# A change to a kernel

A Trainium2 kernel in Tile for eight cores. Each change is traced through the code before it is run; then its result is given, and at the end why.

## The inputs

The reference program's inputs, by name, type and shape, before any split over the cores:

~~~text
x: bfloat16 [8, 256, 64, 64]
L0_conv_w_q: bfloat16 [256, 256]
L0_conv_w_kv: bfloat16 [512, 256]
L0_conv_w_sr: bfloat16 [256, 256, 4, 4]
L0_conv_norm_g: bfloat16 [256]
L0_conv_norm_b: bfloat16 [256]
L0_conv_w_out: bfloat16 [256, 256]
L0_conv_gamma_s: bfloat16 [1]
L1_conv_w_qkv: bfloat16 [768, 256]
L1_conv_w_dw: bfloat16 [768, 1, 5, 5]
L1_conv_w_pw: bfloat16 [96, 8, 8]
L1_conv_w_proj: bfloat16 [256, 512]
L1_conv_bn_gamma: bfloat16 [256]
L1_conv_bn_beta: bfloat16 [256]
L1_conv_bn_mean: bfloat16 [256]
L1_conv_bn_var: bfloat16 [256]
~~~

## The kernel

This version passes the check below. Parts that the changes do not touch are left out, as marked.

~~~python
from contextlib import ExitStack
import concourse.bass as bass
from concourse import mybir
from concourse.libnrt import CoreAddress
from concourse.replica_groups import get_dma_mask_from_physical, logical_to_physical_core_id
BF = mybir.dt.bfloat16
F32 = mybir.dt.float32
A = mybir.AluOpType
AF = mybir.ActivationFunctionType
AX = mybir.AxisListType
N_CORES = 8
HEADS = 8
# ... lines 13 to 16 left out
PADW = 68
# ... lines 18 to 20 left out
class Kernel:
    def __init__(self, tc, ins, outs, es):
        self.tc, self.nc, self.ins, self.out, self.es = tc, tc.nc, ins, outs[0], es
        self.const = es.enter_context(tc.sbuf_pool(name="const", bufs=1))
        self.ps = es.enter_context(tc.psum_pool(name="ps", bufs=2))
        self.turn = 0
    def P(self, dt=F32, tag=None):
        n = 512 if dt == F32 else 1024
        if tag is None:
            tag = "MS"[self.turn % 2]
            self.turn += 1
        return self.ps.tile([128, 2, n], dt, tag=tag, name="P" + tag)
    def transpose_weight(self, src, n_ot, n_ct, dst, copy):
        nc = self.nc
        todo = [(ct, ot) for ct in range(n_ct) for ot in range(n_ot)]
        flat = dst.rearrange("p a b -> p (a b)")
        for s in range(0, len(todo), 16):
            part = todo[s : s + 16]
            p = self.P(BF)
            pf = p[:].rearrange("p a b -> p (a b)")
            for n, (ct, ot) in enumerate(part):
                nc.tensor.transpose(
                    pf[:, n * 128 : (n + 1) * 128], src(ot, ct), self.ident[:]
                )
            copy(flat[:, s * 128 : (s + len(part)) * 128], pf[:, : len(part) * 128])
    def attention_safe(self):
        nc, x, qp, att = self.nc, self.x, self.qp, self.att
        kT, vv, wqT, woT, wzT = self.kT, self.vv, self.wqT, self.woT, self.wzT
        ones, oh, mx, ident = self.ones, self.oh, self.mx, self.ident
        V, S, G, T = nc.vector, nc.scalar, nc.gpsimd, nc.tensor
        for ib in range(8):
            sl = slice(512 * ib, 512 * ib + 512)
# ... lines 53 to 59 left out
            for c in range(4):
                m = mx[c % 2]
                for pr in range(2):
                    pm = self.P(tag="S")
# ... lines 64 to 73 left out
                    V.tensor_reduce(
                        m[:].rearrange("p (a r) -> p a r", r=32)[:, 2 * pr : 2 * pr + 2, 0:2],
                        pm[:].rearrange("p a (g j) -> p a g j", g=2),
# ... lines 77 to 79 left out
                T.transpose(pnm[:, 0, 128 * c : 128 * c + 128], m[:], ident[:])
            nm = att.tile([128, 512], BF, name="nm")
            V.tensor_scalar(nm[:], pnm[:, 0, 0:512], -1.0, None, A.mult)
            ao = att.tile([128, 2, 512], BF, name="ao")
            for g in range(2):
                pav = self.P(tag="M")
                for jb in range(2):
                    for pr in range(2):
                        pst = self.P(tag="S")
                        for a2 in range(2):
                            a = 2 * pr + a2
                            r = slice(32 * a, 32 * a + 32)
                            T.matmul(pst[:, a2], lhsT=kT[r, g, 128 * jb : 128 * jb + 128], rhs=q[r, g], start=True, stop=False)
                        for a2 in range(2):
                            a = 2 * pr + a2
                            r = slice(32 * a, 32 * a + 32)
                            T.matmul(pst[:, a2], lhsT=oh[r, g], rhs=nm[r], start=False, stop=True)
                        e = att.tile([128, 2, 512], BF, name="e", bufs=4)
                        S.activation(e[:], pst[:], AF.Exp)
                        for a2 in range(2):
                            a = 2 * pr + a2
                            r = slice(32 * a, 32 * a + 32)
                            h = 4 * g + a
                            T.matmul(pav[r, 0], lhsT=vv[:, jb, 32 * h : 32 * h + 32], rhs=e[:, a2], start=(jb == 0), stop=(jb == 1), skip_group_check=True)
                            T.matmul(pav[r, 1], lhsT=ones[:], rhs=e[:, a2], start=(jb == 0), stop=(jb == 1), skip_group_check=True)
                rc = att.tile([128, 512], F32, name="rc")
                S.activation(rc[:], pav[:, 1], AF.Ln)
                S.activation(rc[:], rc[:], AF.Exp, scale=-1.0)
                V.tensor_tensor(ao[:, g], pav[:, 0], rc[:], A.mult)
            po = self.P(tag="M")
            for m in range(2):
# ... lines 111 to 127 stand in the diff
        nc, x, qp, att = self.nc, self.x, self.qp, self.att
        kT, vv, wqT, woT = self.kT, self.vv, self.wqT, self.woT
        V, S, G, T = nc.vector, nc.scalar, nc.gpsimd, nc.tensor
        const, ones = self.const, self.ones
        qmx = const.tile([128, 8, 2], F32, name="qmx")
        kmx = const.tile([128, 2], F32, name="kmx")
        V.tensor_reduce(kmx[:], kT[:], axis=AX.X, op=A.max, apply_absolute_value=True)
        qs, es, aos, pavs = {}, {}, {}, {}
        def proj_q(ib):
            sl = slice(512 * ib, 512 * ib + 512)
            pq = self.P(tag="M")
            for g in range(2):
                for ct in range(2):
                    T.matmul(pq[:, g], lhsT=wqT[:, ct, g * 128 : (g + 1) * 128], rhs=x[:, ct, sl], start=(ct == 0), stop=(ct == 1))
            q = qs[ib] = att.tile([128, 2, 512], BF, name="q")
            V.tensor_copy(q[:], pq[:])
            V.tensor_reduce(qmx[:, ib], q[:], axis=AX.X, op=A.max, apply_absolute_value=True)
        def sim(n):
            ib, g, jb = n // 4, n // 2 % 2, n % 2
            q = qs[ib]
            pst = [self.P(tag="S"), self.P(tag="S")]
            for a in range(4):
                r = slice(32 * a, 32 * a + 32)
                T.matmul(pst[a // 2][:, a % 2], lhsT=kT[r, g, 128 * jb : 128 * jb + 128], rhs=q[r, g], start=True, stop=True)
            es[n] = []
            for h in range(2):
                e = att.tile([128, 2, 512], BF, name="e", bufs=4)
                S.activation(e[:], pst[h][:], AF.Exp)
                es[n].append(e)
        def av(n):
            ib, g, jb = n // 4, n // 2 % 2, n % 2
            if jb == 0:
                pavs[0] = self.P(tag="M")
            if n % 4 == 0:
                aos[ib] = att.tile([128, 2, 512], BF, name="ao")
            pav = pavs[0]
            for w in range(2):
                for a in range(4):
                    r = slice(32 * a, 32 * a + 32)
                    h = 4 * g + a
                    T.matmul(pav[r, w], lhsT=ones[:] if w else vv[:, jb, 32 * h : 32 * h + 32], rhs=es[n][a // 2][:, a % 2], start=(jb == 0), stop=(jb == 1), skip_group_check=True)
            del es[n]
            if jb == 1:
                rc = att.tile([128, 512], F32, name="rc")
                S.activation(rc[:], pav[:, 1], AF.Ln)
                S.activation(rc[:], rc[:], AF.Exp, scale=-1.0)
                V.tensor_tensor(aos[ib][:, g], pav[:, 0], rc[:], A.mult)
        def out(ib):
            sl = slice(512 * ib, 512 * ib + 512)
            po = self.P(tag="M")
            for m in range(2):
                for g in range(2):
                    T.matmul(po[:, m], lhsT=woT[:, g, m * 128 : (m + 1) * 128], rhs=aos[ib][:, g], start=(g == 0), stop=(g == 1))
            V.tensor_tensor(x[:, :, sl], po[:], x[:, :, sl], A.add)
        def flag():
            qm = const.tile([128, 2], F32, name="qm")
            V.tensor_reduce(qm[:], qmx[:].rearrange("p b g -> p g b"), axis=AX.X, op=A.max)
            V.tensor_tensor(qm[:], qm[:], kmx[:], A.mult)
            pb = self.P(tag="M")
            T.matmul(pb[0:1, 0, 0:128], lhsT=qm[:, 0:1], rhs=self.ident32[:], start=True, stop=True)
            T.matmul(pb[0:1, 1, 0:128], lhsT=qm[:, 1:2], rhs=self.ident32[:], start=True, stop=True)
            hb = const.tile([1, 2, 4], F32, name="hb")
            V.tensor_reduce(hb[:], pb[0:1, :, 0:128].rearrange("p g (a c) -> p g a c", c=32), axis=AX.X, op=A.add)
            ok = const.tile([1, 8], F32, name="ok")
            V.tensor_scalar(ok[:], hb[:].rearrange("p g a -> p (g a)"), LOGIT_CAP, None, A.is_le)
            oks = const.tile([1, 1], F32, name="oks")
            V.tensor_reduce(oks[:], ok[:], axis=AX.X, op=A.min)
            flg = const.tile([1, 1], mybir.dt.int32, name="flg")
            V.tensor_scalar(flg[:], oks[:], -1.0, 1.0, A.mult, A.add)
# ... lines 197 to 203 stand in the diff
                proj_q(ib + 1)
                if ib == 6:
                    flg = flag()
# ... lines 207 to 224 stand in the diff
        for arm in tc.SwitchCoreId([mybir.EngineType.Pool], n=128):
            rank = arm.logical % N_CORES
            dst = logical_to_physical_core_id(arm.logical - rank, arm.node_id_4)
            if rank != 0:
                mask = get_dma_mask_from_physical(int(arm) % 128, dst)
                peer = CoreAddress.from_physical(dst)
                for m in range(2):
                    cc.remote_dma(
                        ya[rank - 1, m], y[:, m], remote_sem=cc.sems[k],
                        pid=peer.pnc, routing_id=peer.rid, dma_engine_mask=mask,
                    )
            elif k == 0:
                cc.wait_entry_barrier(synchronizes=[y_[:] for y_ in self.yas])
    def land(self, cc, k, ya, outv):
        tc, nc = self.tc, self.nc
        for arm in tc.SwitchCoreId([mybir.EngineType.Pool], n=128):
            rank = arm.logical % N_CORES
            if rank == 0:
                base, n = arm.logical, 0
                for r in range(1, N_CORES):
                    src = logical_to_physical_core_id(base + r, arm.node_id_4)
                    n += bin(get_dma_mask_from_physical(src, int(arm) % 128)).count("1")
                cc.wait_inc(cc.sems[k], 2 * n, acquire=[ya[:]])
    def store(self, ya, outv):
        tc, nc = self.tc, self.nc
        for arm in tc.SwitchCoreId([mybir.EngineType.SP], n=128):
            if arm.logical % N_CORES == 0:
                nc.sync.dma_start(out=outv.rearrange("b m p n -> (b m p) n"), in_=ya[:].rearrange("b m p n -> (b m p) n"))
    def build(self):
        tc, nc, ins = self.tc, self.nc, self.ins
        const = self.const
        V, S, G, T = nc.vector, nc.scalar, nc.gpsimd, nc.tensor
        S.preload_act_table_set("natural_log_exp_and_others")
        x = const.tile([128, 2, 4096], BF, name="x")
        xin = ins["x"].rearrange("b (t p) h w -> p t (b h w)", p=128)
        pro_es = ExitStack()
        pro = pro_es.enter_context(tc.sbuf_pool(name="pro", bufs=1))
# ... lines 262 to 272 left out
        wp_n = pro.tile([128, 2, 512], BF, name="wp_n")
        nc.scalar.dma_start(out=wp_n[:], in_=ins["L1_conv_w_proj"].rearrange("(t p) c -> p t c", p=128))
        wz_n = pro.tile([128, 6, 256], BF, name="wz_n")
        dw = pro.tile([128, 6, 25], BF, name="dw")
# ... lines 277 to 280 left out
        for y in range(3):
            for u in range(2):
                t = 2 * y + u
                nc.gpsimd.dma_start(out=wz_n[:, t], in_=wz_in[y, u])
                nc.gpsimd.dma_start(out=dw[:, t], in_=dw_in[y, u])
                nc.gpsimd.dma_start(out=pw[:, t], in_=pw_in[y, u])
        vecs = {}
        small = pro.tile([128, 7, 2], BF, name="small")
        for n, k in enumerate(["L0_conv_norm_g", "L0_conv_norm_b", "L1_conv_bn_gamma", "L1_conv_bn_beta", "L1_conv_bn_mean", "L1_conv_bn_var"]):
            nc.scalar.dma_start(out=small[:, n], in_=ins[k].rearrange("(t p) -> p t", p=128))
        nc.scalar.dma_start(out=small[:, 6, 0:1], in_=ins["L0_conv_gamma_s"].rearrange("(p o) -> p o", o=1).broadcast_to([128, 1]))
        smf = const.tile([128, 7, 2], F32, name="smf")
        V.tensor_copy(smf[:, 0:6], small[:, 0:6])
        V.tensor_copy(smf[:, 6, 0:1], small[:, 6, 0:1])
        ident = const.tile([128, 128], BF, name="ident")
        self.ident = ident
        G.memset(ident[:], 0.0)
        G.affine_select(out=ident[:], in_=ident[:], compare_op=A.not_equal, fill=1.0, base=0, pattern=[[-1, 128]], channel_multiplier=1)
        mask8 = const.tile([128, 16, 8], BF, name="mask8")
        G.memset(mask8[:], 1.0)
        G.affine_select(out=mask8[:], in_=mask8[:], compare_op=A.is_ge, fill=0.0, base=0, pattern=[[-8, 16], [0, 8]], channel_multiplier=1)
        G.affine_select(out=mask8[:], in_=mask8[:], compare_op=A.is_ge, fill=0.0, base=7, pattern=[[8, 16], [0, 8]], channel_multiplier=-1)
        mask8f = mask8[:].rearrange("p a b -> p (a b)")
        ident32 = const.tile([128, 128], F32, name="ident32")
        self.ident32 = ident32
        V.tensor_copy(ident32[:], ident[:])
        ones = const.tile([128, 32], BF, name="ones")
        G.memset(ones[:], 1.0)
        oh = const.tile([128, 2, 128], BF, name="oh")
        G.memset(oh[:], 0.0)
        for a in range(4):
            for g in range(2):
                G.affine_select(out=oh[:, g], in_=oh[:, g], compare_op=A.not_equal, fill=1.0, base=-(32 * a + g), pattern=[[0, 128]], channel_multiplier=1)
        fold = const.tile([128, 4, 32], BF, name="fold")
# ... lines 315 to 332 stand in the diff
        V.tensor_scalar(tmp[:], smf[:, 5], BN_EPS, None, A.add)
        S.activation(tmp[:], tmp[:], AF.Ln)
        S.activation(tmp[:], tmp[:], AF.Exp, scale=-0.5)
        V.tensor_tensor(inv[:], smf[:, 2], tmp[:], A.mult)
        V.tensor_tensor(bnb[:], smf[:, 4], inv[:], A.mult)
        V.tensor_tensor(bnb[:], smf[:, 3], bnb[:], A.subtract)
        for t in range(2):
            V.tensor_scalar(wp_n[:, t], wp_n[:, t], inv[:, t : t + 1], None, A.mult)
            V.tensor_scalar(wo_n[:, t], wo_n[:, t], smf[:, 6, 0:1], None, A.mult)
        vcopy = lambda o, i: V.tensor_copy(o, i)
        scopy = lambda o, i: S.copy(o, i)
        wsrT = pro.tile([128, 32, 256], BF, name="wsrT")
        wsr_v = wsr_n[:].rearrange("p t (k c s) -> p t k s c", k=2, s=16)
        self.transpose_weight(lambda ot, k: wsr_v[:, ot, k // 16, k % 16], 2, 32, wsrT[:], vcopy)
        wqT = const.tile([128, 2, 256], BF, name="wqT")
        self.transpose_weight(lambda ot, ct: wq_n[:, ot, ct * 128 : (ct + 1) * 128], 2, 2, wqT[:], scopy)
        wkvT = const.tile([128, 2, 512], BF, name="wkvT")
        self.transpose_weight(lambda ot, ct: wkv_n[:, ot, ct * 128 : (ct + 1) * 128], 4, 2, wkvT[:], scopy)
        woT = const.tile([128, 2, 256], BF, name="woT")
# ... lines 352 to 360 stand in the diff
            pw[:].unsqueeze(2).broadcast_to([128, 6, 16, 8]),
            mask8[:].unsqueeze(1).broadcast_to([128, 6, 16, 8]),
            A.mult,
        )
        pbd = self.P(BF)
        pbf = pbd[:].rearrange("p a b -> p (a b)")
        for t in range(6):
            T.transpose(pbf[:, t * 128 : (t + 1) * 128], bd[:, t], ident[:])
        bt = pro.tile([128, 6, 32], BF, name="bt")
        for i in range(4):
            V.tensor_copy(
# ... lines 372 to 384 stand in the diff
        for m in range(2):
            for k in range(32):
                ct, tap = k // 16, k % 16
                T.matmul(
                    psr[:, m, 0:256],
                    lhsT=wsrT[:, k, 128 * m : 128 * m + 128],
                    rhs=xs[:, ct, :, tap // 4, :, tap % 4],
                    start=(k == 0),
                    stop=(k == 31),
                )
        xrb = pro.tile([128, 2, 256], BF, name="xrb")
        S.copy(xrb[:], psr[:, :, 0:256])
        avg = pro.tile([128, 128], BF, name="avg")
        V.memset(avg[:], 1.0 / 256.0)
        pst_ = self.P()
        for m in range(2):
            T.matmul(pst_[:, 0, 0:256], lhsT=avg[:], rhs=xrb[:, m], start=(m == 0), stop=(m == 1))
        mu = pro.tile([128, 256], F32, name="mu")
        S.copy(mu[:], pst_[:, 0, 0:256])
        xc = pro.tile([128, 2, 256], F32, name="xc")
        V.tensor_tensor(xc[:], psr[:, :, 0:256], mu[:].unsqueeze(1).broadcast_to([128, 2, 256]), A.subtract)
        sq = pro.tile([128, 2, 256], BF, name="sq")
        V.tensor_tensor(sq[:], xc[:], xc[:], A.mult)
        for m in range(2):
            T.matmul(pst_[:, 1, 0:256], lhsT=avg[:], rhs=sq[:, m], start=(m == 0), stop=(m == 1))
        rs = pro.tile([128, 256], F32, name="rs")
        S.activation(rs[:], pst_[:, 1, 0:256], AF.Ln, bias=eps_t[:, 1:2])
        S.activation(rs[:], rs[:], AF.Exp, scale=-0.5)
        V.tensor_tensor(xc[:], xc[:], rs[:].unsqueeze(1).broadcast_to([128, 2, 256]), A.mult)
        for m in range(2):
            V.tensor_scalar(xrT[:, m], xc[:, m], smf[:, 0, m : m + 1], smf[:, 1, m : m + 1], A.mult, A.add)
        kT = const.tile([128, 2, 256], BF, name="kT")
        vv = const.tile([128, 2, 256], BF, name="vv")
        pk = self.P()
        for g in range(2):
            for ct in range(2):
                T.matmul(pk[:, g, 0:256], lhsT=wkvT[:, ct, g * 128 : (g + 1) * 128], rhs=xrT[:, ct], start=(ct == 0), stop=(ct == 1))
        V.tensor_scalar(kT[:], pk[:, :, 0:256], D ** -0.5, None, A.mult)
        pv = self.P()
        for jb in range(2):
            for ct in range(2):
                T.matmul(pv[:, jb, 0:256], lhsT=xrT[:, ct, jb * 128 : (jb + 1) * 128], rhs=wkvT[:, ct, 256:512], start=(ct == 0), stop=(ct == 1))
        V.tensor_copy(vv[:], pv[:, :, 0:256])
        pro_es.close()
        self.x, self.xin, self.qp = x, xin, qp
        self.kT, self.vv, self.wqT, self.woT, self.wzT = kT, vv, wqT, woT, wzT
        self.ones, self.oh, self.mx = ones, oh, mx
        att_es = ExitStack()
        self.att = att_es.enter_context(tc.sbuf_pool(name="att", bufs=2))
        bad = self.attention_fast()
        with tc.If(bad != 0):
            for t in range(2):
                nc.sync.dma_start(out=x[:, t], in_=xin[:, t])
            self.attention_safe()
# ... lines 439 to 620 stand in the diff
def kernel(tc, ins, outs):
    with ExitStack() as es:
        Kernel(tc, ins, outs, es).build()
~~~

## The check

Each version is built for the chip and then run in the instruction-level simulator with its race detector on. The run must end, and the outputs must be finite and agree with the reference within bounds. A version can fail by a data race, a semaphore race, a deadlock, NaN or inf, wrong values, a read of memory that it has not written, or a refusal by the build. The simulator fills memory that was never written with NaN and refuses most reads of bytes that still belong to an earlier tile. Tile gives a tile its slot at its first write; tiles of one tag take their slots in the order in which the code first writes them, while other ready work may be reordered; a deadlock over slots is found when the kernel is built.

## Change 1, to the kernel above

~~~diff
--- before.py
+++ after.py
@@ -111,17 +111,28 @@
                 for g in range(2):
                     T.matmul(po[:, m], lhsT=woT[:, g, m * 128 : (m + 1) * 128], rhs=ao[:, g], start=(g == 0), stop=(g == 1))
             V.tensor_tensor(x[:, :, sl], po[:], x[:, :, sl], A.add)
-            for t2 in range(3):
-                self.qkv(ib, t2, S.copy)
-    def qkv(self, ib, t2, copy):
+            if ib % 2 == 1:
+                for s2 in range(6):
+                    self.qkv(ib // 2, s2, S.copy)
+    def qkv(self, c, s2, copy):
         T, x, qp, wzT = self.nc.tensor, self.x, self.qp, self.wzT
-        sl = slice(512 * ib, 512 * ib + 512)
+        xr = x[:].rearrange("p t (h r w) -> p t h r w", r=2, w=64)
         pz = self.P(tag="M")
-        for t in (2 * t2, 2 * t2 + 1):
+        for k in range(2):
+            s = 2 * s2 + k
             for ct in range(2):
-                T.matmul(pz[:, t % 2], lhsT=wzT[:, ct, t * 128 : (t + 1) * 128], rhs=x[:, ct, sl], start=(ct == 0), stop=(ct == 1))
+                for blk in range(2):
+                    for par in range(2):
+                        o = 256 * (s // 4) + 32 * (2 * (s % 4) + blk)
+                        at = 64 * blk + 32 * par
+                        T.matmul(
+                            pz[at : at + 32, k],
+                            lhsT=wzT[:, ct, o : o + 32],
+                            rhs=xr[:, ct, 8 * c : 8 * c + 8, par],
+                            start=(ct == 0), stop=(ct == 1), skip_group_check=True,
+                        )
         copy(
-            qp[:, 2 * t2 : 2 * t2 + 2, 2 + 8 * ib : 10 + 8 * ib, 2:66],
+            qp[:, 2 * s2 : 2 * s2 + 2, 1 + 8 * c : 9 + 8 * c, 2:66],
             pz[:].rearrange("p t (h w) -> p t h w", w=64),
         )
     def attention_fast(self):
@@ -197,7 +208,7 @@
             return flg
         proj_q(0)
         sim(0)
-        flg = None
+        flg, todo = None, []
         for n in range(32):
             ib, s = n // 4, n % 4
             if s == 2 and ib < 7:
@@ -207,18 +218,16 @@
             if n < 31:
                 sim(n + 1)
             av(n)
-            if s == 0 and ib >= 2:
-                self.qkv(ib - 2, 2, V.tensor_copy)
             if s == 1 and ib >= 1:
                 out(ib - 1)
-            if s == 2 and ib >= 1:
-                self.qkv(ib - 1, 0, V.tensor_copy)
-            if s == 3 and ib >= 1:
-                self.qkv(ib - 1, 1, V.tensor_copy)
-        self.qkv(6, 2, V.tensor_copy)
+            elif todo:
+                self.qkv(*todo.pop(0), V.tensor_copy)
+            if s == 1 and ib >= 1 and ib % 2 == 0:
+                todo += [(ib // 2 - 1, s2) for s2 in range(6)]
         out(7)
-        for t2 in range(3):
-            self.qkv(7, t2, S.copy if t2 == 1 else V.tensor_copy)
+        todo += [(3, s2) for s2 in range(6)]
+        for k, t in enumerate(todo):
+            self.qkv(*t, S.copy if k % 2 else V.tensor_copy)
         return nc.values_load(flg[:], min_val=0, max_val=1)
     def send(self, cc, k, y, ya):
         tc = self.tc
@@ -315,18 +324,32 @@
         G.memset(fold[:], 0.0)
         for a in range(-3, 4):
             G.affine_select(out=fold[:], in_=fold[:], compare_op=A.not_equal, fill=1.0, base=32 * a, pattern=[[-32, 4], [-1, 32]], channel_multiplier=1)
+        fold32 = const.tile([128, 2, 2, 32], F32, name="fold32")
+        for par in range(2):
+            V.tensor_copy(fold32[:, :, par], ident[:].rearrange("p (b r c) -> p b r c", b=2, r=2)[:, :, 0])
+        foldx = const.tile([128, 2, 2, 32], F32, name="foldx")
+        for par in range(2):
+            V.tensor_copy(foldx[:, :, par], ident[:].rearrange("p (b r c) -> p b r c", b=2, r=2)[:, :, 1])
+        V.tensor_tensor(fold32[:], fold32[:], foldx[:], A.add)
+        m8 = const.tile([128, 32], BF, name="m8")
+        for i in range(4):
+            V.tensor_copy(m8[32 * i : 32 * i + 32], mask8f[32 * i : 32 * i + 32, 32 * i : 32 * i + 32])
+        ex = const.tile([128, 16, 8], BF, name="ex")
+        G.memset(ex[:], 0.0)
+        for t in range(4):
+            G.affine_select(out=ex[:], in_=ex[:], compare_op=A.not_equal, fill=1.0, base=-32 * t, pattern=[[-1, 16], [0, 8]], channel_multiplier=1)
+        exf = ex[:].rearrange("p a b -> p (a b)")
         eps_t = const.tile([128, 2], F32, name="eps_t")
         V.memset(eps_t[:, 0:1], ATT_EPS)
         V.memset(eps_t[:, 1:2], SR_EPS)
         mx = [const.tile([128, 128], BF, name=f"mx{i}") for i in range(2)]
         for m in mx:
             V.memset(m[:], 0.0)
-        qp = const.tile([128, 6, PADW, PADW], BF, name="qp")
-        for t in range(6):
-            G.memset(qp[:, t, 0:2], 0.0)
-            G.memset(qp[:, t, 66:68], 0.0)
-            G.memset(qp[:, t, 2:66, 0:2], 0.0)
-            G.memset(qp[:, t, 2:66, 66:68], 0.0)
+        qp = const.tile([128, 12, 34, PADW], BF, name="qp")
+        G.memset(qp[:, :, 0], 0.0)
+        G.memset(qp[:, :, 33], 0.0)
+        G.memset(qp[:, :, 1:33, 0:2], 0.0)
+        G.memset(qp[:, :, 1:33, 66:68], 0.0)
         inv = const.tile([128, 2], F32, name="inv")
         bnb = const.tile([128, 2], F32, name="bnb")
         tmp = const.tile([128, 2], F32, name="tmp")
@@ -352,9 +375,16 @@
         self.transpose_weight(lambda ot, ct: wo_n[:, ot, ct * 128 : (ct + 1) * 128], 2, 2, woT[:], scopy)
         wzT = const.tile([128, 2, 768], BF, name="wzT")
         self.transpose_weight(lambda ot, ct: wz_n[:, ot, ct * 128 : (ct + 1) * 128], 6, 2, wzT[:], scopy)
-        wpT = const.tile([128, 4, 256], BF, name="wpT")
-        self.transpose_weight(lambda ot, ct: wp_n[:, ot, ct * 128 : (ct + 1) * 128], 2, 4, wpT[:], scopy)
-        wc = const.tile([128, 6, 25, 32], BF, name="wc")
+        wp2 = pro.tile([128, 2, 4, 2, 2, 32], BF, name="wp2")
+        for t in range(2):
+            for par in range(2):
+                V.tensor_copy(wp2[:, t, :, :, par], wp_n[:, t, 0:256].rearrange("p (a b c) -> p a b c", a=4, b=2))
+        wp2f = wp2[:].rearrange("p t a b d c -> p t (a b d c)")
+        wpR = const.tile([128, 4, 256], BF, name="wpR")
+        self.transpose_weight(lambda ot, ct: wp2f[:, ot, ct * 128 : (ct + 1) * 128], 2, 4, wpR[:], scopy)
+        wpA = const.tile([128, 2, 256], BF, name="wpA")
+        self.transpose_weight(lambda ot, ct: wp_n[:, ot, 256 + ct * 128 : 256 + (ct + 1) * 128], 2, 2, wpA[:], scopy)
+        wc = const.tile([128, 12, 3, 5, 64], BF, name="wc")
         bd = pro.tile([128, 6, 128], BF, name="bd")
         V.tensor_tensor(
             bd[:].rearrange("p t (g i) -> p t g i", i=8),
@@ -372,13 +402,35 @@
                 bt[32 * i : 32 * i + 32],
                 pbf[32 * i : 32 * i + 32, : 6 * 128].rearrange("p (t k) -> p t k", t=6)[:, :, 32 * i : 32 * i + 32],
             )
-        for t in range(6):
-            G.tensor_tensor(
-                wc[:, t],
-                bt[:, t].unsqueeze(1).broadcast_to([128, 25, 32]),
-                dw[:, t].unsqueeze(2).broadcast_to([128, 25, 32]),
-                A.mult,
-            )
+        perm = pro.tile([128, 2, 2, 2, 2, 32], BF, name="perm")
+        V.memset(perm[:], 0.0)
+        for hi in range(2):
+            V.tensor_copy(perm[:, :, hi, :, hi], ident[:].rearrange("p (q b c) -> p q b c", q=2, b=2))
+        dwp = pro.tile([128, 6, 35], BF, name="dwp")
+        V.memset(dwp[:], 0.0)
+        V.tensor_copy(dwp[:, :, 5:30], dw[:])
+        b2 = pro.tile([128, 6, 2, 32], BF, name="b2")
+        dw6 = pro.tile([128, 6, 2, 30], BF, name="dw6")
+        pw2 = self.P()
+        pd2 = self.P()
+        for q in range(2):
+            for hi in range(2):
+                pm_ = perm[:, q, hi].rearrange("p a b c -> p (a b c)")
+                T.matmul(pw2[:, q, 0:192], lhsT=pm_, rhs=bt[:].rearrange("p t c -> p (t c)"), start=(hi == 0), stop=(hi == 1))
+                T.matmul(pd2[:, q, 0:180], lhsT=pm_, rhs=dwp[:, :, 5 * hi : 5 * hi + 30], start=(hi == 0), stop=(hi == 1))
+        for q in range(2):
+            V.tensor_copy(b2[:, :, q], pw2[:, q, 0:192].rearrange("p (t c) -> p t c", t=6))
+            V.tensor_copy(dw6[:, :, q], pd2[:, q, 0:180].rearrange("p (t c) -> p t c", t=6))
+        b2f = b2[:].rearrange("p t q c -> p (t q) c")
+        d6f = dw6[:].rearrange("p t q (k c) -> p (t q) k c", c=5)
+        for dp in range(3):
+            for ho in range(2):
+                G.tensor_tensor(
+                    wc[:, :, dp, :, 32 * ho : 32 * ho + 32],
+                    b2f.unsqueeze(2).broadcast_to([128, 12, 5, 32]),
+                    d6f[:, :, 2 * dp + 1 - ho].unsqueeze(3).broadcast_to([128, 12, 5, 32]),
+                    A.mult,
+                )
         xs = x[:].rearrange("p t (h a w b) -> p t h a w b", h=16, a=4, b=4)
         xrT = pro.tile([128, 2, 256], BF, name="xrT")
         psr = self.P()
@@ -439,182 +491,248 @@
         att_es.close()
         l1 = self.es.enter_context(tc.sbuf_pool(name="l1", bufs=1))
         rot = self.es.enter_context(tc.sbuf_pool(name="rot", bufs=2))
-        kvr = l1.tile([128, 2, 132], F32, name="kvr")
+        rq = l1.tile([128, 4, 4, 512], BF, name="rq")
+        aq = l1.tile([128, 8, 2, 512], BF, name="aq")
+        mask16 = mask8[:, :, 0]
+        kvm = l1.tile([128, 4, 2, 2, 32], BF, name="kvm")
+        V.memset(kvm[:], 0.0)
+        ksr = l1.tile([128, 4], F32, name="ksr")
+        pkv, kvts = {}, {}
+        def raw_t(n):
+            pr, h = n // 2, n % 2
+            pt = self.P(BF, tag="M")
+            for y in range(2):
+                for k in range(8):
+                    rp = 1 + 16 * h + 2 * k
+                    T.transpose(pt[:, y, 128 * k : 128 * k + 128], qp[:, 4 + 4 * y + pr, rp : rp + 2, 2:66], ident[:])
+            kvt = kvts[n] = rot.tile([128, 2, 1024], BF, name="kvt")
+            V.tensor_scalar(kvt[:, 0], pt[:, 0], 0.0, None, A.max)
+            S.copy(kvt[:, 1], pt[:, 1])
+        def raw_mm(n):
+            pr, h = n // 2, n % 2
+            if h == 0:
+                pkv[pr] = self.P(tag="S")
+            p, kvt = pkv[pr], kvts.pop(n)
+            for k in range(8):
+                cs = slice(128 * k, 128 * k + 128)
+                st, sp = n % 2 == 0 and k == 0, n % 2 == 1 and k == 7
+                T.matmul(p[:, 0, 0:128], lhsT=kvt[:, 1, cs], rhs=kvt[:, 0, cs], start=st, stop=sp)
+                T.matmul(p[:, 1, 0:1], lhsT=kvt[:, 0, cs], rhs=ones[:, 0:1], start=st, stop=sp)
+            if h == 1:
+                for blk in range(2):
+                    for par in range(2):
+                        at = 64 * blk + 32 * par
+                        r_ = slice(at, at + 32)
+                        V.tensor_tensor(
+                            kvm[r_, pr, blk],
+                            p[r_, 0, at : at + 32].unsqueeze(1).broadcast_to([32, 2, 32]),
+                            m8[r_].unsqueeze(1).broadcast_to([32, 2, 32]),
+                            A.mult,
+                        )
+                V.tensor_copy(ksr[:, pr : pr + 1], p[:, 1, 0:1])
+        raw_t(0)
+        for n in range(8):
+            if n < 7:
+                raw_t(n + 1)
+            raw_mm(n)
+        for pr in range(4):
+            V.tensor_scalar(
+                rq[:, pr].rearrange("p c (h w) -> p (c h) w", w=64), qp[:, pr, 1:33, 2:66], 0.0, None, A.max
+            )
+        dnr = l1.tile([128, 4, 2, 16], BF, name="dnr")
+        wmr = l1.tile([128, 4, 256], BF, name="wmr")
+        foldf = fold32[:].rearrange("p a b c -> p (a b c)")
+        def raw_weights():
+            pks = self.P(tag="M")
+            T.matmul(pks[:, 0, 0:4], lhsT=foldf, rhs=ksr[:], start=True, stop=True)
+            ks = l1.tile([128, 4], F32, name="ksr2")
+            V.tensor_copy(ks[:], pks[:, 0, 0:4])
+            for pr in range(4):
+                V.tensor_scalar(dnr[:, pr], mask16.unsqueeze(1).broadcast_to([128, 2, 16]), ks[:, pr : pr + 1], None, A.mult)
+            pm = self.P(tag="M")
+            pmf = pm[:].rearrange("p a (b n) -> p (a b) n", n=256)
+            for pr in range(4):
+                T.matmul(pmf[:, pr], lhsT=kvm[:, pr].rearrange("p a b c -> p (a b c)"), rhs=wpR[:, pr], start=True, stop=True)
+            V.tensor_copy(wmr[:], pmf)
+        def den(q, dn):
+            pd = self.P(tag="M")
+            for n in range(8):
+                t = slice(32 * (n % 4), 32 * (n % 4) + 32)
+                T.matmul(pd[t, n // 4], lhsT=dn(n).rearrange("p a b -> p (a b)"), rhs=q(n), start=True, stop=True, skip_group_check=True)
+            l = rot.tile([128, 2, 512], F32, name="l")
+            S.activation(l[:], pd[:], AF.Ln, bias=eps_t[:, 0:1])
+            rd = rot.tile([128, 2, 512], BF, name="rd")
+            S.activation(rd[:], l[:], AF.Exp, scale=-1.0)
+            return rd
+        def scale_q(q, rd, h):
+            pe = [self.P(tag="M"), self.P(tag="M")]
+            for k in range(4):
+                t = slice(32 * k, 32 * k + 32)
+                T.matmul(pe[k // 2][:, k % 2], lhsT=exf[t], rhs=rd[t, h], start=True, stop=True)
+            for k in range(4):
+                V.tensor_tensor(q(4 * h + k), pe[k // 2][:, k % 2], q(4 * h + k), A.mult)
+        def raw_den(r):
+            q = lambda n: rq[:, n % 4, 2 * r + n // 4]
+            return q, den(q, lambda n: dnr[:, n % 4])
+        ksp = l1.tile([128, 8, 2], F32, name="ksp")
         kva = l1.tile([128, 2, 32], F32, name="kva")
-        V.memset(kvr[:], 0.0)
-        V.memset(kva[:], 0.0)
-        rq = l1.tile([128, 2, 4096], BF, name="rq")
-        for u in range(2):
-            for r in range(4):
-                G.tensor_scalar(
-                    rq[:, u, 1024 * r : 1024 * r + 1024].rearrange("p (h w) -> p h w", w=64),
-                    qp[:, u, 2 + 16 * r : 18 + 16 * r, 2:66], 0.0, None, A.max,
+        def conv(s, r):
+            p = self.P(tag="S")
+            for dp in range(3):
+                for dx in range(5):
+                    for a in range(2):
+                        for c in range(2):
+                            rp = 16 * r + 8 * c + dp
+                            k_ = slice(64 * a, 64 * a + 64)
+                            T.matmul(
+                                p[64 * c : 64 * c + 64, a],
+                                lhsT=wc[k_, s, dp, dx],
+                                rhs=qp[k_, s, rp : rp + 8, dx : dx + 64],
+                                start=(dp == 0 and dx == 0),
+                                stop=(dp == 2 and dx == 4),
+                                skip_group_check=True,
+                            )
+            return p
+        kts, vts = {}, {}
+        def conv_k(pr, r):
+            p = conv(4 + pr, r)
+            kc = rot.tile([128, 2, 512], BF, name="kc")
+            for a in range(2):
+                S.activation(kc[:, a], p[:, a], AF.Relu, accum_out=ksp[:, 2 * pr + a, r : r + 1])
+            kt = kts[pr, r] = rot.tile([128, 16, 2, 32], BF, name=f"kt{r}")
+            for a in range(2):
+                V.transpose(kt[:, :, a], kc[:, a].rearrange("p (b c) -> p b c", c=32))
+        def conv_v(pr, r):
+            p = conv(8 + pr, r)
+            vc = rot.tile([128, 2, 512], BF, name="vc")
+            S.copy(vc[:], p[:])
+            vt = vts[pr, r] = rot.tile([128, 16, 2, 32], BF, name=f"vt{r}")
+            for a in range(2):
+                V.transpose(vt[:, :, a], vc[:, a].rearrange("p (b c) -> p b c", c=32))
+        def conv_q(pr, r):
+            p = conv(pr, r)
+            S.activation(aq[:, 2 * pr : 2 * pr + 2, r], p[:], AF.Relu)
+        def agg_kv(pr):
+            pka = self.P(tag="M")
+            o = 64 * (pr % 2)
+            for r in range(2):
+                kt, vt = kts.pop((pr, r)), vts.pop((pr, r))
+                for pb in range(16):
+                    T.matmul(
+                        pka[o : o + 64, 0, 0:64],
+                        lhsT=vt[:, pb].rearrange("p a c -> p (a c)"),
+                        rhs=kt[:, pb].rearrange("p a c -> p (a c)"),
+                        start=(r == 0 and pb == 0), stop=(r == 1 and pb == 15),
+                    )
+            for a in range(2):
+                at = o + 32 * a
+                V.tensor_copy(kva[at : at + 32, pr // 2], pka[at : at + 32, 0, 32 * a : 32 * a + 32])
+        kam = l1.tile([128, 2, 4, 32], BF, name="kam")
+        wma = l1.tile([128, 8, 256], BF, name="wma")
+        dna = l1.tile([128, 8, 2, 16], BF, name="dna")
+        fold4 = l1.tile([128, 128], F32, name="fold4")
+        V.tensor_copy(fold4[:], fold[:].rearrange("p a b -> p (a b)"))
+        def agg_weights():
+            for u in range(2):
+                V.tensor_tensor(
+                    kam[:, u],
+                    kva[:, u].unsqueeze(1).broadcast_to([128, 4, 32]),
+                    m8[:].unsqueeze(1).broadcast_to([128, 4, 32]),
+                    A.mult,
                 )
-        qf = qp[:].rearrange("p t h w -> p t (h w)")
-        for u in range(2):
-            for c0 in range(0, 34, 8):
-                n = min(8, 34 - c0)
-                kvt = rot.tile([128, 2, 1024], BF, name="kvt")
-                pt = self.P(BF)
-                for y in range(2):
-                    for c in range(n):
-                        at = 2 * PADW + 128 * (c0 + c)
-                        T.transpose(pt[:, y, 128 * c : 128 * c + 128], qf[:, 2 + 2 * y + u, at : at + 128], ident[:])
-                V.tensor_scalar(kvt[:, 0, : 128 * n], pt[:, 0, : 128 * n], 0.0, None, A.max)
-                V.tensor_copy(kvt[:, 1, : 128 * n], pt[:, 1, : 128 * n])
-                pkv = self.P()
-                for c in range(n):
-                    cs = slice(128 * c, 128 * c + 128)
-                    T.matmul(pkv[:, 0, 0:128], lhsT=kvt[:, 1, cs], rhs=kvt[:, 0, cs], start=(c == 0), stop=(c == n - 1))
-                    T.matmul(pkv[:, 1, 0:1], lhsT=kvt[:, 0, cs], rhs=ones[:, 0:1], start=(c == 0), stop=(c == n - 1))
-                V.tensor_tensor(kvr[:, u, 0:128], pkv[:, 0, 0:128], kvr[:, u, 0:128], A.add)
-                V.tensor_tensor(kvr[:, u, 128:129], pkv[:, 1, 0:1], kvr[:, u, 128:129], A.add)
-        aq = l1.tile([128, 2, 4, 2, 512], BF, name="aq")
-        ksp = l1.tile([128, 2, 4, 2], F32, name="ksp")
-        def conv(t, r, sink):
-            pcs = [self.P(), self.P()]
-            for tap in range(25):
-                dy, dx = tap // 5, tap % 5
-                for i in range(4):
-                    for j in range(4):
-                        row = 32 * r + 8 * j + dy
-                        T.matmul(
-                            pcs[i // 2][32 * j : 32 * j + 32, i % 2],
-                            lhsT=wc[32 * i : 32 * i + 32, t, tap],
-                            rhs=qp[32 * i : 32 * i + 32, t, row : row + 8, dx : dx + 64],
-                            start=(tap == 0),
-                            stop=(tap == 24),
-                            skip_group_check=True,
-                        )
-            sink(pcs)
-        for u in range(2):
-            for r in range(2):
-                kt = rot.tile([128, 4, 512], BF, name="kt")
-                vt = rot.tile([128, 4, 512], BF, name="vt")
-                def ksink(pcs):
-                    kc = rot.tile([128, 4, 512], BF, name="kc")
-                    for i in range(4):
-                        S.activation(kc[:, i], pcs[i // 2][:, i % 2], AF.Relu, accum_out=ksp[:, u, i, r : r + 1])
-                    for i in range(4):
-                        V.transpose(kt[:, i], kc[:, i])
-                def vsink(pcs):
-                    vc = rot.tile([128, 4, 512], BF, name="vc")
-                    for h in range(2):
-                        S.copy(vc[:, 2 * h : 2 * h + 2], pcs[h][:])
-                    for i in range(4):
-                        V.transpose(vt[:, i], vc[:, i])
-                conv(2 + u, r, ksink)
-                conv(4 + u, r, vsink)
-                pka = self.P()
-                for i in range(4):
-                    for pb in range(16):
-                        T.matmul(
-                            pka[32 * i : 32 * i + 32, 0, 0:32],
-                            lhsT=vt[:, i, 32 * pb : 32 * pb + 32],
-                            rhs=kt[:, i, 32 * pb : 32 * pb + 32],
-                            start=(pb == 0),
-                            stop=(pb == 15),
-                            skip_group_check=True,
-                        )
-                V.tensor_tensor(kva[:, u], pka[:, 0, 0:32], kva[:, u], A.add)
-        for u in range(2):
-            for r in range(2):
-                def qsink(pcs):
-                    for h in range(2):
-                        S.activation(aq[:, u, 2 * h : 2 * h + 2, r], pcs[h][:], AF.Relu)
-                conv(u, r, qsink)
-        kvm = l1.tile([128, 2, 128], BF, name="kvm")
-        dnr = l1.tile([128, 2, 128], BF, name="dnr")
-        for u in range(2):
-            V.tensor_tensor(kvm[:, u], kvr[:, u, 0:128], mask8f, A.mult)
-            V.tensor_scalar(dnr[:, u], mask8f, kvr[:, u, 128:129], None, A.mult)
-        wmr = l1.tile([128, 2, 256], BF, name="wmr")
-        pw_ = self.P()
-        for u in range(2):
-            T.matmul(pw_[:, u, 0:256], lhsT=kvm[:, u], rhs=wpT[:, u], start=True, stop=True)
-        V.tensor_copy(wmr[:], pw_[:, :, 0:256])
-        kam = l1.tile([128, 2, 4, 32], BF, name="kam")
-        m8 = l1.tile([128, 32], BF, name="m8")
-        for i in range(4):
-            V.tensor_copy(m8[32 * i : 32 * i + 32], mask8f[32 * i : 32 * i + 32, 32 * i : 32 * i + 32])
-        for u in range(2):
-            V.tensor_tensor(
-                kam[:, u],
-                kva[:, u].unsqueeze(1).broadcast_to([128, 4, 32]),
-                m8[:].unsqueeze(1).broadcast_to([128, 4, 32]),
-                A.mult,
-            )
-        wma = l1.tile([128, 2, 4, 256], BF, name="wma")
-        for i2 in range(2):
-            for u in range(2):
-                pa = self.P()
-                for ii in range(2):
-                    i = 2 * i2 + ii
-                    r_ = slice(32 * i, 32 * i + 32)
-                    T.matmul(pa[:, ii, 0:256], lhsT=kam[r_, u].rearrange("p j d -> p (j d)"), rhs=wpT[r_, 2 + u], start=True, stop=True)
-                V.tensor_copy(wma[:, u, 2 * i2 : 2 * i2 + 2], pa[:, :, 0:256])
-        ksb = l1.tile([128, 8], F32, name="ksb")
-        ksh = l1.tile([128, 8], BF, name="ksh")
-        ksl = l1.tile([128, 8], BF, name="ksl")
-        V.tensor_tensor(ksb[:], ksp[:].rearrange("p u i r -> p (u i) r")[:, :, 0], ksp[:].rearrange("p u i r -> p (u i) r")[:, :, 1], A.add)
-        V.tensor_copy(ksh[:], ksb[:])
-        V.tensor_tensor(ksl[:], ksb[:], ksh[:], A.subtract)
-        pks = self.P()
-        foldf = fold[:].rearrange("p a b -> p (a b)")
-        T.matmul(pks[:, 0, 0:8], lhsT=foldf, rhs=ksh[:], start=True, stop=False)
-        T.matmul(pks[:, 0, 0:8], lhsT=foldf, rhs=ksl[:], start=False, stop=True)
-        ks = l1.tile([128, 8], F32, name="ks")
-        V.tensor_copy(ks[:], pks[:, 0, 0:8])
-        dna = l1.tile([128, 8, 128], BF, name="dna")
-        for b in range(8):
-            V.tensor_scalar(dna[:, b], mask8f, ks[:, b : b + 1], None, A.mult)
+            for i2 in range(2):
+                for u in range(2):
+                    pa = self.P(tag="M")
+                    for ii in range(2):
+                        i = 2 * i2 + ii
+                        r_ = slice(32 * i, 32 * i + 32)
+                        T.matmul(pa[:, ii, 0:256], lhsT=kam[r_, u].rearrange("p j d -> p (j d)"), rhs=wpA[r_, u], start=True, stop=True)
+                    V.tensor_copy(wma[:, 4 * u + 2 * i2 : 4 * u + 2 * i2 + 2], pa[:, :, 0:256])
+            ksb = l1.tile([128, 8], F32, name="ksb")
+            V.tensor_tensor(ksb[:], ksp[:, :, 0], ksp[:, :, 1], A.add)
+            pks = self.P(tag="M")
+            T.matmul(pks[:, 0, 0:8], lhsT=fold4[:], rhs=ksb[:], start=True, stop=True)
+            ks = l1.tile([128, 8], F32, name="ks")
+            V.tensor_copy(ks[:], pks[:, 0, 0:8])
+            for b in range(8):
+                V.tensor_scalar(dna[:, b], mask16.unsqueeze(1).broadcast_to([128, 2, 16]), ks[:, b : b + 1], None, A.mult)
+        xr = x[:].rearrange("p t (h r w) -> p t h r w", r=2, w=64)
+        pys = {}
+        def proj_raw(r, m, tag):
+            py = pys[r, m] = [self.P(tag=tag), self.P(tag=tag)]
+            ms = slice(128 * m, 128 * m + 128)
+            def raw(flip, start):
+                for pr in range(4):
+                    for c in range(2):
+                        for ho in range(2):
+                            at = 64 * (c ^ flip) + 32 * ho
+                            T.matmul(py[c][:, ho], lhsT=wmr[at : at + 32, pr, ms], rhs=rq[at : at + 32, pr, 2 * r + c], start=(start and pr == 0), stop=False)
+            raw(1, True)
+            for c in range(2):
+                for ho in range(2):
+                    T.matmul(py[c][:, ho], lhsT=ident[:], rhs=xr[:, m, 16 * r + 8 * c : 16 * r + 8 * c + 8, ho], start=False, stop=False)
+            raw(0, False)
+        def proj_agg(r, m):
+            py = pys.pop((r, m))
+            ms = slice(128 * m, 128 * m + 128)
+            for b in range(8):
+                for j in range(4):
+                    js = slice(32 * j, 32 * j + 32)
+                    T.matmul(py[j // 2][:, j % 2], lhsT=wma[js, b, ms], rhs=aq[js, b, r], start=False, stop=(b == 7))
+            for c in range(2):
+                o = xr[:, m, 16 * r + 8 * c : 16 * r + 8 * c + 8].rearrange("p h r w -> p r h w")
+                i = py[c][:].rearrange("p r (h w) -> p r h w", w=64)
+                if c:
+                    S.activation(o, i, AF.Identity, bias=bnb[:, m : m + 1])
+                else:
+                    V.tensor_scalar(o, i, bnb[:, m : m + 1], None, A.add)
+            nc.sync.dma_start(out=outv[0, m, :, 2048 * r : 2048 * r + 2048], in_=x[:, m, 2048 * r : 2048 * r + 2048])
         ya = [nc.dram_tensor(f"y_all{r}", [7, 2, 128, 2048], BF) for r in range(2)]
         outv = self.out.rearrange("b (m p) h w -> b m p (h w)", p=128)
-        aqf = aq[:].rearrange("p u i r n -> p (u i) r n")
-        def recip(pd):
-            l = rot.tile([128, 2, 512], F32, name="l")
-            S.activation(l[:], pd[:], AF.Ln, bias=eps_t[:, 0:1])
-            rr = rot.tile([128, 2, 512], BF, name="rr")
-            S.activation(rr[:], l[:], AF.Exp, scale=-1.0)
-            return rr
-        ys = [x[:, :, 2048 * r : 2048 * r + 2048] for r in range(2)]
         self.yas = ya
         with tc.collective(replica_groups=[list(range(N_CORES))], shared_outs=[y_[:] for y_ in ya], sems=2) as cc:
-            for r in range(2):
-                qa = rot.tile([128, 8, 512], BF, name="qa", bufs=1)
-                for b2 in range(4):
-                    pd = self.P()
-                    for k in range(2):
-                        b = 2 * b2 + k
-                        T.matmul(pd[:, k], lhsT=dna[:, b], rhs=aqf[:, b, r], start=True, stop=True)
-                    rr = recip(pd)
-                    V.tensor_tensor(qa[:, 2 * b2 : 2 * b2 + 2], aqf[:, 2 * b2 : 2 * b2 + 2, r], rr[:], A.mult)
-                qr = rot.tile([128, 2, 4, 512], BF, name="qr", bufs=1)
-                for u in range(2):
-                    for j2 in range(2):
-                        pd = self.P()
-                        for k in range(2):
-                            n = 2048 * r + 512 * (2 * j2 + k)
-                            T.matmul(pd[:, k], lhsT=dnr[:, u], rhs=rq[:, u, n : n + 512], start=True, stop=True)
-                        rr = recip(pd)
-                        n = 2048 * r + 1024 * j2
-                        V.tensor_tensor(qr[:, u, 2 * j2 : 2 * j2 + 2], rq[:, u, n : n + 1024].rearrange("p (k n) -> p k n", k=2), rr[:], A.mult)
-                for m in range(2):
-                    py = [self.P(), self.P()]
-                    ms = slice(128 * m, 128 * m + 128)
-                    for u in range(2):
-                        for j in range(4):
-                            T.matmul(py[j // 2][:, j % 2], lhsT=wmr[:, u, ms], rhs=qr[:, u, j], start=(u == 0), stop=False)
-                    for b in range(8):
-                        for j in range(4):
-                            js = slice(32 * j, 32 * j + 32)
-                            T.matmul(py[j // 2][:, j % 2], lhsT=wma[js, b // 4, b % 4, ms], rhs=qa[js, b], start=False, stop=(b == 7))
-                    for h in range(2):
-                        n = 2048 * r + 1024 * h
-                        y = x[:, m, n : n + 1024]
-                        V.scalar_tensor_tensor(y, py[h][:].rearrange("p a b -> p (a b)"), bnb[:, m : m + 1], x[:, m, n : n + 1024], A.add, A.add)
-                    nc.sync.dma_start(out=outv[0, m, :, 2048 * r : 2048 * r + 2048], in_=ys[r][:, m])
-                self.send(cc, r, ys[r], ya[r])
+            raw_weights()
+            pend = None
+            for pr in range(4):
+                conv_k(pr, 0)
+                if pend is not None:
+                    agg_kv(pend)
+                conv_k(pr, 1)
+                if pr < 2:
+                    q_, rd_ = raw_den(pr)
+                conv_v(pr, 0)
+                if pr < 2:
+                    scale_q(q_, rd_, 0)
+                    scale_q(q_, rd_, 1)
+                conv_v(pr, 1)
+                pend = pr
+            conv_q(0, 0)
+            agg_kv(3)
+            conv_q(1, 0)
+            agg_weights()
+            conv_q(2, 0)
+            conv_q(3, 0)
+            aqr = [lambda n, r=r: aq[:, n, r] for r in range(2)]
+            conv_q(0, 1)
+            rd = den(aqr[0], lambda n: dna[:, n])
+            conv_q(1, 1)
+            scale_q(aqr[0], rd, 0)
+            scale_q(aqr[0], rd, 1)
+            conv_q(2, 1)
+            proj_raw(0, 0, "M")
+            proj_agg(0, 0)
+            conv_q(3, 1)
+            proj_raw(0, 1, "M")
+            proj_agg(0, 1)
+            self.send(cc, 0, x[:, :, 0:2048], ya[0])
+            proj_raw(1, 0, "S")
+            rd = den(aqr[1], lambda n: dna[:, n])
+            scale_q(aqr[1], rd, 0)
+            scale_q(aqr[1], rd, 1)
+            proj_agg(1, 0)
+            proj_raw(1, 1, "M")
+            proj_agg(1, 1)
+            self.send(cc, 1, x[:, :, 2048:4096], ya[1])
             for r in range(2):
                 self.land(cc, r, ya[r], None)
                 self.store(ya[r], outv[1:8, :, :, 2048 * r : 2048 * r + 2048])
~~~

### Trace

1. The diff, hunk by hunk.
- `qkv` is redrawn per 16-row chunk `c` and slot pair `s2`: tag "M", 32-partition outputs, `qp` rows 1+8c..9+8c.
- `attention_fast` replaces fixed calls with a `todo` list.
- New constants `fold32`, `foldx`, `m8`, `ex`; `qp` becomes [128,12,34,68] with four memsets.
- `wpT` splits into `wpR` and `wpA`; `wc` becomes [128,12,3,5,64].
- `perm`, `dwp`, `b2`, `dw6` and PSUM `pw2`, `pd2` build `wc`.
- The L1 part is rewritten: raw KV, 64x64 convolution, denominators, projection with the residual through `ident`; compute moves inside the collective.

2. `qkv` placement. For s=5, blk=1, par=0: o = 256+32·3 = 352, at = 64. `xr[:, ct, 8c:8c+8, par]` has 8·64 = 512 columns, one bank. `ct` is outermost after `k`, so each quadrant of bank k gets `start` at ct=0 and accumulates at ct=1. Could one quadrant's start clear another's bits? The Trainium skill's PSUM page says that the clear covers bank × written quadrants, and each output is exactly one quadrant. Closed. Chunks 0..3 fill rows 1..32; memsets fill rows 0 and 33 and columns 0:2, 66:68. All bytes of `qp` are written.

3. The `todo` schedule. At ib=2, s=1, `out(1)` runs, then (0,0..5) is appended; chunk 0 needs `x` of ib 0 and 1, both done. Pops fall at ib 2 s=2,3; ib 3 s=0,2,3; ib 4 s=0: six, before the next append. At ib=6 the list gets chunk 2; five are popped by n=31, one remains, and chunk 3 follows `out(7)`. All 24 calls occur. Tag "M": at s=0 or 2 `pav` holds one slot over to the next n, and `qkv` uses the other and frees it by its copy. No cycle. The safe path calls chunk ib//2 after odd ib, also in order.

4. Weights. `perm[:, :, hi, :, hi]` is [128,2,2,32], as is `ident` split q,b,c. The product moves channel 64q+32blk+c to partition (blk,par=hi,c); accumulation over hi fills both parities. `pw2` and `pd2` use bank q each (192 and 180 fp32), so their interleaved groups do not share banks. `dwp` holds taps at 5:30 of 35, so `dw6` row k is dw row k+par−1.
For output parity ho and pair offset dp, the tap row should be 2dp+par−ho; k=2dp+1−ho gives just that. Ends: dp=0, ho=1, par=0 gives row −1, a zero; dp=2, ho=0, par=1 gives row 5, a zero. `wc` outputs and both broadcasts are [128,12,5,32], in SBUF, so legal for GpSimd.

5. `wp2` is copied after `wp_n` is scaled by `inv`; 512 columns give four 128-column transposes, matching `wpR`. `wpA` takes channels 256..511. `fold32[p,b,par,c]` is 1 where p has block b and channel c in either parity. `ex` is 1 at p=32t+a for a<16. These are all finite and written before use.

6. Raw KV. rp = 1+16h+2k: first 1, middle 17 (h=1,k=0), last 31, two rows each. Sixteen bf16 transposes fill two 2 KiB banks. The transpose input is [128,2,64], a two-dimensional free pattern with count 128; stationary operands already have strided views (`wsr_v`), and the step is legal along the partition. `p[:,0,0:128]` and `p[:,1,0:1]` are in separate banks, started at even n k=0, and stopped at odd n k=7. `kvm` gets only equal-parity blocks, broadcast over two columns of parity; the `wpR` product then sums both parities. `m8` is in SBUF and `p` is the only PSUM input. The [32,2,32] accesses begin at quadrant boundaries.

7. `raw_weights`: two products share each bank of `pm`, each with start and stop. Does the second start damage the first? The PSUM page says that only bits are cleared, not data, and nothing accumulates afterwards. Closed.

8. Convolution. Input row tile a goes to `p[..., a]`, bank a; c chooses partitions 64c. Do two row tiles meet in one bank? No: row tile 0 only writes bank 0, tile 1 only bank 1. rp = 16r+8c+dp reaches at most 16+8+2+8 = 34, the row count. Start and stop fall once per (a,c).
`kt[:, :, a]` and its input are both [128,16,32] of bf16; 32x32 blocks land with partition = pixel, free = channel. `agg_kv` contracts all 128 pixels into a 64x64 product, and its diagonal blocks reach `kva` at o+32a. The four pairs fill both u and all quadrants. `kam`'s 32-row products go to distinct banks ii.

9. Slots for held tiles. `kt0(pr+1)` is written before `agg_kv(pr)`; does that need a third slot? The names `kt0` and `kt1` differ, giving two slots each; the passing `mx0`, `mx1` in a one-buffer pool show that distinct names are distinct slots. Two suffice. `proj_raw(0,0,"M")` fills both M slots, and `proj_agg(0,0)` needs no other tile. `proj_raw(1,0,"S")` fills both S after all convolutions; `den` and `scale_q` in between use M. `scale_q` needs two M after `pd` is read by Ln. No cycle.

10. Denominators: `pd[t, n//4]` covers all four quadrants of both banks for n=0..7, so Ln reads only written data. `scale_q` puts row tile k in bank `pe[k//2][:, k%2]`, four distinct banks. For raw, n=4h+k is pair k, chunk 2r+h, agreeing with `rq`.

11. Projection. With flip=1, `py[0][:,0]` is written by row tile 64; with flip=0 by row tile 0. Can these overlap in one bank? The PSUM page forbids different row tiles on one bank simultaneously. Between them stand the `ident` matmuls with all 128 rows, one per bank, so a 64-row tile and a 0-row tile are never adjacent on a bank; a full-row matmul occupies every row group. Afterwards raw(0) and `proj_agg` use tile 32j for j=2c+ho, the same per bank. Start occurs only at flip=1, pr=0.
Terms: two flips cover both blocks of parity ho; `ident` adds x; eight b add the aggregate. `bnb` is added on evacuation. This reproduces the old sum.

12. Evacuation: `py[0]` on VectorE, `py[1]` on ScalarE, in different tiles. The residual reads of that m precede the writes, ordered through `py`. The r=1 writes begin at column 2048, disjoint from `x[:, :, 0:2048]` being sent. Semaphore counts in `send` and `land` are unchanged, and each rank still sends two transfers per k.

13. Space: `qp` is 55488 bytes before and after; `wc` grows 13440 bytes, while `rot` shrinks by 24576 (`qa`, `qr` and halved `kt`, `vt`, `kc`, `vc`, against doubled names). No strain.

14. No fault has been found. The riskiest access is the row-tile switch on a `py` bank, closed by the full-row `rhs=xr[:, m, ...]` matmul between `raw(1, True)` and `raw(0, False)`; the residual risk is a builder check on the three-dimensional transpose operands. The forecast is a pass.

Verdict before the run: it passes the check (chance of passing: 77 in 100).

### Result

The version was refused by the build.

~~~text
AssertionError: matmul: the stationary operand (lhsT) lowers to [[27744, 128], [68, 2], [1, 64]], which must be a [K, M] pattern with exactly one free dimension (got 3 dims including the partition dim); slice or rearrange lhsT so its free dims merge (the compiler back end: "RHS AP can only have one free dimension")
~~~

## Trying a fix

The message refuses a stationary operand with two free dimensions. Its partition step 27744 is 12·34·68, the row of `qp`; [68, 2] and [1, 64] are `qp[:, 4 + 4 * y + pr, rp : rp + 2, 2:66]` in `raw_t`, since a transpose takes its data as `lhsT`. Two rows of 64 pixels lie 68 apart and cannot merge. Step 6 took `wsr_v` as precedent, but that view has one strided free dimension. A repair that keeps the 128-column transposes needs 128-element runs of one step that cover every pixel once. Rows 1 to 32 with their zero pads are 32·68 = 2176 = 17·128 contiguous elements from offset 68; zero pads add nothing to either product. A bank holds eight blocks, so 17 go in pieces of 6, 6 and 5, without a staging copy. The other printed stationary operands have one free dimension.

~~~diff
--- before.py
+++ after.py
@@ -499,25 +499,28 @@
         ksr = l1.tile([128, 4], F32, name="ksr")
         pkv, kvts = {}, {}
+        qf = qp[:].rearrange("p t h w -> p t (h w)")
         def raw_t(n):
-            pr, h = n // 2, n % 2
+            pr, h = n // 3, n % 3
+            nb = min(6, 17 - 6 * h)
             pt = self.P(BF, tag="M")
             for y in range(2):
-                for k in range(8):
-                    rp = 1 + 16 * h + 2 * k
-                    T.transpose(pt[:, y, 128 * k : 128 * k + 128], qp[:, 4 + 4 * y + pr, rp : rp + 2, 2:66], ident[:])
+                for k in range(nb):
+                    at = PADW + 128 * (6 * h + k)
+                    T.transpose(pt[:, y, 128 * k : 128 * k + 128], qf[:, 4 + 4 * y + pr, at : at + 128], ident[:])
             kvt = kvts[n] = rot.tile([128, 2, 1024], BF, name="kvt")
-            V.tensor_scalar(kvt[:, 0], pt[:, 0], 0.0, None, A.max)
-            S.copy(kvt[:, 1], pt[:, 1])
+            V.tensor_scalar(kvt[:, 0, : 128 * nb], pt[:, 0, : 128 * nb], 0.0, None, A.max)
+            S.copy(kvt[:, 1, : 128 * nb], pt[:, 1, : 128 * nb])
         def raw_mm(n):
-            pr, h = n // 2, n % 2
+            pr, h = n // 3, n % 3
+            nb = min(6, 17 - 6 * h)
             if h == 0:
                 pkv[pr] = self.P(tag="S")
             p, kvt = pkv[pr], kvts.pop(n)
-            for k in range(8):
+            for k in range(nb):
                 cs = slice(128 * k, 128 * k + 128)
-                st, sp = n % 2 == 0 and k == 0, n % 2 == 1 and k == 7
+                st, sp = h == 0 and k == 0, h == 2 and k == nb - 1
                 T.matmul(p[:, 0, 0:128], lhsT=kvt[:, 1, cs], rhs=kvt[:, 0, cs], start=st, stop=sp)
                 T.matmul(p[:, 1, 0:1], lhsT=kvt[:, 0, cs], rhs=ones[:, 0:1], start=st, stop=sp)
-            if h == 1:
+            if h == 2:
                 for blk in range(2):
                     for par in range(2):
@@ -532,6 +535,6 @@
                 V.tensor_copy(ksr[:, pr : pr + 1], p[:, 1, 0:1])
         raw_t(0)
-        for n in range(8):
-            if n < 7:
+        for n in range(12):
+            if n < 11:
                 raw_t(n + 1)
             raw_mm(n)
~~~

Each transpose now reads 128 contiguous elements, the form that the passing kernel used. The last block ends at 68 + 2176 = 2244, the end of row 32, and only written columns are evacuated. One start and one stop remain per pair; two `kvt` tiles live at once, and space is unchanged. The main risk is a later fault hidden by the refusal, such as the strided outputs of `V.transpose` in the convolutions or a row-tile switch. A pass is likelier than not. Chance of passing: 75 in 100.

The patched version failed with a data race.

~~~text
concourse.bass_interp.WorkerRaceCondition: Worker process crashed during simulation: 1 (exit code 1), 2 (exit code 1), 3 (exit code 1), 4 (exit code 1), 5 (exit code 1), 6 (exit code 1), 7 (exit code 1), 8 (exit code 1)
Worker 1 raised bass_rust.PsumBankConflict: PSUM bank conflict (core 0): PE WRITE(PM_5713) and the earlier PE WRITE(PM_5713) both use PSUM bank 2, partitions 0-31, and nothing orders them: the earlier instruction is PE instruction #5762 and engine PE is only synchronized with PE instructions through #5646. PSUM collision: two Tensor Engine matmuls from different row tiles (stationary operands at SBUF partitions 64 and 0, tiling mode 32x128) write the same PSUM bank quadrant (partitions 0-127 and 0-127) without ordering. The PE array runs different row tiles of one tiling mode concurrently; on  [cut]
[cut]
~~~

### A second try, on top of the first

The first refusal is gone; a fault that it hid now shows. The message, cut near its end, names two unordered `PM_5713` writes to bank 2, from row tiles 64 and 0 in mode 32x128. Within one tag-M tile this fits `proj_raw`: `py[0][:, 0]` is written from `at` = 64 by `raw(1, True)` and from `at` = 0 by `raw(0, False)`. Steps 11 and 14 took the `ident` matmul between them as ordering; the detector counts only synchronization, through #5646, before #5762. `proj_agg` keeps tile 32j on each bank, matching flip 0, so only flip 1 adds a second row tile. This repair sums both blocks without it. All 128 rows with weights zeroed for the other parity do; `agg_weights` and `scale_q` already use one row tile per bank.

~~~diff
--- before.py
+++ after.py
@@ -544,5 +544,6 @@
             )
         dnr = l1.tile([128, 4, 2, 16], BF, name="dnr")
-        wmr = l1.tile([128, 4, 256], BF, name="wmr")
+        wmr = l1.tile([128, 4, 2, 256], BF, name="wmr")
+        V.memset(wmr[:], 0.0)
         foldf = fold32[:].rearrange("p a b c -> p (a b c)")
         def raw_weights():
@@ -557,5 +558,8 @@
             for pr in range(4):
                 T.matmul(pmf[:, pr], lhsT=kvm[:, pr].rearrange("p a b c -> p (a b c)"), rhs=wpR[:, pr], start=True, stop=True)
-            V.tensor_copy(wmr[:], pmf)
+            for blk in range(2):
+                for par in range(2):
+                    at = 64 * blk + 32 * par
+                    V.tensor_copy(wmr[at : at + 32, :, par], pmf[at : at + 32])
         def den(q, dn):
             pd = self.P(tag="M")
@@ -665,15 +669,11 @@
             py = pys[r, m] = [self.P(tag=tag), self.P(tag=tag)]
             ms = slice(128 * m, 128 * m + 128)
-            def raw(flip, start):
-                for pr in range(4):
-                    for c in range(2):
-                        for ho in range(2):
-                            at = 64 * (c ^ flip) + 32 * ho
-                            T.matmul(py[c][:, ho], lhsT=wmr[at : at + 32, pr, ms], rhs=rq[at : at + 32, pr, 2 * r + c], start=(start and pr == 0), stop=False)
-            raw(1, True)
+            for pr in range(4):
+                for c in range(2):
+                    for ho in range(2):
+                        T.matmul(py[c][:, ho], lhsT=wmr[:, pr, ho, ms], rhs=rq[:, pr, 2 * r + c], start=(pr == 0), stop=False)
             for c in range(2):
                 for ho in range(2):
                     T.matmul(py[c][:, ho], lhsT=ident[:], rhs=xr[:, m, 16 * r + 8 * c : 16 * r + 8 * c + 8, ho], start=False, stop=False)
-            raw(0, False)
         def proj_agg(r, m):
             py = pys.pop((r, m))
~~~

Each `py` bank now gets full-row matmuls and then a single 32-row tile, 32j, so no two row tiles of one mode meet there. The first run raised nothing between the 64-row-start tile and the full-row `ident` matmul, so that mode switch should hold. The zeroed rows meet finite `rq`, and `wmr` grows by only 2048 bytes per partition. Untested remains what follows: the aggregate projection, sends and final values. A pass is likely. Chance of passing: 82 in 100.

The patched version passed the check.

The last run confirms that both messages are gone and the outputs agree; the patched version was not run on a chip. The patch cures both faults for the check. It gives up the concurrent 32-row raw products of `proj_raw`: 16 full-row matmuls replace 32, half their rows zeros. Where the second try says "The first run raised nothing", only the run of the first patch can be meant, since the build refused change 1 before anything ran. The hunks of the second patch were not tested singly.

## Why change 1 failed

The rule that decides the refusal, exactly one free dimension for `lhsT`, is stated by the message itself. The replaced code kept it by slicing `qf[:, 2 + 2 * y + u, at : at + 128]`, flat and across the pads.

The race has its own rule. The Trainium skill's PSUM page says that column tiles may share a bank at the same time, different row tiles may not, and that software has to order them. Within one tile, Tile gives two TensorE accesses to one bank queue order and nothing more. The full-row matmul issued between the two row tiles did not order them for the detector.

Before the change, `lhsT=wmr[:, u, ms]` used all 128 rows, and `lhsT=wma[js, b // 4, b % 4, ms]` then gave each bank of `py` one row tile. The second patch restores that pattern while it keeps the new parity layout and the residual through `ident`.

On a chip. The build refuses this version, so no program exists and nothing reaches a chip.

The trace in hindsight. Step 6 went wrong. It described the operand correctly as [128,2,64], then closed it with "stationary operands already have strided views (`wsr_v`), and the step is legal along the partition". `wsr_v[:, ot, k // 16, k % 16]` leaves one free dim, `c`, with a step of 16. It is precedent for a stride, not for two free dims. The removed loop gave another sign: it carried the pads along in 34 flat chunks of 128 per tensor.

Step 11 asked the right question about two row tiles on a `py` bank, but answered it with adjacency. That no two such tiles stand next to each other is not the test; the detector asks for synchronization between them. Comparing with the old projection would have shown that `flip` was new, and that no bank of `py` had met two row tiles before.

Step 12 says that each rank sends two transfers per `k`. `send` issues them only under `if rank != 0:`, so rank 0 sends none; neither failure turns on this.

Step 14 named both places, the row-tile switch and "a builder check on the three-dimensional transpose operands". It held the first closed and left the second as residual risk, and still forecast a pass. The sums in step 13 recount correctly: `wc` grows by 13440 bytes and `rot` shrinks by 24576.

To carry over. When a change gives a matmul's `lhsT` or a transpose's input a view of several dims, such as a window of a padded buffer, write out its free dims and check that they merge into one; a precedent with one strided free dim does not cover two. When matmuls of one tiling mode write the same 32-partition quadrant of a PSUM bank, list the row tile of each; two different ones need a synchronization between them, and a full-row matmul in between does not count as one for the check.
